# A change to a kernel

A Trainium2 kernel in Tile. Each change is traced through the code before it is run; then its result is given, and at the end why.

## The inputs

From the reference program:

~~~python
kernel_name = 'mk_seq_preln_d1_jaxref_r4_4589a2'
~~~

The reference program's inputs, by name, type and shape:

~~~text
L0_attn_hidden_states: float32 [4, 512, 512]
L0_attn_Wq: float32 [512, 1024]
L0_attn_Wk: float32 [512, 1024]
L0_attn_Wv: float32 [512, 2048]
L0_attn_Wg: float32 [512, 2048]
L0_attn_Ws: float32 [512, 1024]
L0_attn_Wo: float32 [2048, 512]
L0_attn_g_norm_weight: float32 [128]
L0_ffn_gate_w: float32 [512, 1536]
L0_ffn_up_w: float32 [512, 1536]
L0_ffn_down_w: float32 [1536, 512]
L0_ffn_gate_scale: float32 [1536]
L0_ffn_up_scale: float32 [1536]
L0_ffn_down_scale: float32 [512]
~~~

## The kernel

This version passes the check below.

~~~python
from contextlib import ExitStack
import concourse.bass as bass
import concourse.tile as tile
from concourse import mybir
from concourse._compat import with_exitstack
from concourse.masks import make_identity
F32 = mybir.dt.float32
I32 = mybir.dt.int32
AF = mybir.ActivationFunctionType
ALU = mybir.AluOpType
AX = mybir.AxisListType
P = 128
EPS = 1e-5
@with_exitstack
def kernel_body(
    ctx: ExitStack,
    tc: tile.TileContext,
    x: bass.AP,
    Wq: bass.AP,
    Wk: bass.AP,
    Wv: bass.AP,
    Wg: bass.AP,
    Ws: bass.AP,
    Wo: bass.AP,
    g_norm: bass.AP,
    gate_w: bass.AP,
    up_w: bass.AP,
    down_w: bass.AP,
    gate_scale: bass.AP,
    up_scale: bass.AP,
    down_scale: bass.AP,
    out: bass.AP,
):
    nc = tc.nc
    B, T, D = x.shape
    DK = M = 64
    DV = 128
    H = Wq.shape[1] // DK
    FF = gate_w.shape[1]
    NT = T // P
    KC = D // P
    HG = 2
    NG = H // HG
    HM = HG * M
    HV = HG * DV
    FC = 3
    NFC = FF // P
    NFG = NFC // FC
    QSCALE = DK ** -0.5
    const = ctx.enter_context(tc.tile_pool(name="const", bufs=1))
    resid = ctx.enter_context(tc.tile_pool(name="resid", bufs=1))
    wpool = ctx.enter_context(tc.tile_pool(name="wpool", bufs=2))
    one = ctx.enter_context(tc.tile_pool(name="one", bufs=1))
    two = ctx.enter_context(tc.tile_pool(name="two", bufs=2))
    ps = ctx.enter_context(tc.tile_pool(name="ps", bufs=2, space=bass.MemoryType.PSUM))
    ps1 = ctx.enter_context(tc.tile_pool(name="ps1", bufs=1, space=bass.MemoryType.PSUM))
    x1 = [resid.tile([P, NT, D], F32, tag=f"x1_{b}", name=f"x1_{b}") for b in range(B)]
    def load_x(b, split):
        src = x[b].rearrange("(n p) d -> p n d", p=P)
        if split:
            for n in range(NT):
                nc.sync.dma_start(x1[b][:, n, :], src[:, n, :])
        else:
            nc.sync.dma_start(x1[b], src)
    WCOLS = max(3 * KC * HM + 2 * KC * HV + HG * D, 2 * KC * FC * P + FC * D)
    def cut(w, start, chunks, width):
        return w[:, start : start + chunks * width].rearrange("p (c n) -> p c n", c=chunks)
    def load_attn_weights(g):
        w = wpool.tile([P, WCOLS], F32, tag="w", name=f"wa_{g}")
        v, at = {}, 0
        for nm, src, width in (("s", Ws, HM), ("q", Wq, HM), ("k", Wk, HM), ("v", Wv, HV), ("g", Wg, HV)):
            v[nm] = cut(w, at, KC, width)
            at += KC * width
            nc.sync.dma_start(
                v[nm], src[:, g * width : (g + 1) * width].rearrange("(c p) n -> p c n", p=P)
            )
        v["o"] = cut(w, at, HG, D)
        nc.sync.dma_start(v["o"], Wo[g * HV : (g + 1) * HV, :].rearrange("(c p) n -> p c n", p=P))
        return v
    def load_ffn_weights(j):
        w = wpool.tile([P, WCOLS], F32, tag="w", name=f"wf_{j}")
        width = FC * P
        v, at = {"all": w}, 0
        for nm, src in (("gate", gate_w), ("up", up_w)):
            v[nm] = cut(w, at, KC, width)
            at += KC * width
            nc.sync.dma_start(
                v[nm], src[:, j * width : (j + 1) * width].rearrange("(c p) n -> p c n", p=P)
            )
        v["down"] = cut(w, at, FC, D)
        nc.sync.dma_start(
            v["down"], down_w[j * width : (j + 1) * width, :].rearrange("(c p) n -> p c n", p=P)
        )
        return v
    aw = {}
    load_x(0, True)
    aw[0] = load_attn_weights(0)
    for b in range(1, B):
        load_x(b, False)
    aw[1] = load_attn_weights(1)
    ident = const.tile([P, P], F32, tag="ident", name="ident")
    make_identity(nc, ident)
    tri = const.tile([P, P], F32, tag="tri", name="tri")
    nc.gpsimd.memset(tri, 1.0)
    nc.gpsimd.affine_select(
        out=tri,
        in_=tri,
        compare_op=ALU.is_ge,
        fill=0.0,
        base=0,
        pattern=[[1, P]],
        channel_multiplier=-1,
    )
    dsc = const.tile([P, D], F32, tag="dsc", name="dsc")
    nc.gpsimd.dma_start(dsc, down_scale.partition_broadcast(P))
    NS = 2 * NFC + 1
    srow = const.tile([NS, P], F32, tag="srow", name="srow")
    nc.gpsimd.dma_start(srow[0:NFC, :], gate_scale.rearrange("(c p) -> c p", p=P))
    nc.gpsimd.dma_start(srow[NFC : 2 * NFC, :], up_scale.rearrange("(c p) -> c p", p=P))
    nc.gpsimd.dma_start(srow[2 * NFC : NS, :], g_norm.rearrange("(c p) -> c p", p=P))
    scol = const.tile([P, NS], F32, tag="scol", name="scol")
    pt = ps.tile([P, 512], F32, tag="tr", name="ps_scol")
    nc.tensor.transpose(pt[:, :NS], srow, ident[:NS, :NS])
    nc.vector.tensor_copy(scol, pt[:, :NS])
    gwh = const.tile([P, 1], F32, tag="gwh", name="gwh")
    nc.vector.tensor_scalar_mul(gwh, scol[:, 2 * NFC : NS], 0.5)
    bd = const.tile([P, HM], F32, tag="bd", name="bd")
    bd2 = const.tile([P, HV], F32, tag="bd2", name="bd2")
    for t, width in ((bd, M), (bd2, DV)):
        nc.gpsimd.memset(t, 0.0)
        for h in range(HG):
            nc.gpsimd.memset(t[h * M : (h + 1) * M, h * width : (h + 1) * width], 1.0)
    mhalf = const.tile([P, NT * HG], F32, tag="mhalf", name="mhalf")
    nc.gpsimd.memset(mhalf, -0.5)
    xnT = [None] * B
    def layernorm_T(b, which):
        src = x1[b]
        dst = resid.tile([P, KC, T], F32, tag=f"xnT_{b}", name=f"xnT{which}_{b}")
        stats = two.tile([P, NT, 6], F32, tag="stats", name=f"stats{which}_{b}")
        mv = two.tile([P, NT, 2], F32, tag="mv", name=f"mv{which}_{b}")
        rstd = two.tile([P, NT], F32, tag="rstd", name=f"rstd{which}_{b}")
        for n in range(NT):
            nc.vector.bn_stats(stats[:, n, :], src[:, n, :])
            nc.vector.bn_aggr(mv[:, n, :], stats[:, n, :])
        nc.vector.tensor_scalar_add(rstd, mv[:, :, 1], EPS)
        nc.gpsimd.tensor_tensor(rstd, rstd, mhalf[:, :NT], ALU.pow)
        for n in range(NT):
            xn = two.tile([P, D], F32, tag="xn", name=f"xn{which}_{b}_{n}")
            nc.vector.tensor_scalar(
                xn, src[:, n, :], mv[:, n, 0:1], rstd[:, n : n + 1], ALU.subtract, ALU.mult
            )
            pt = ps.tile([P, KC, P], F32, tag="tr", name=f"ps_xn{which}_{b}_{n}")
            for c in range(KC):
                nc.tensor.transpose(pt[:, c, :], xn[:, c * P : (c + 1) * P], ident)
            nc.scalar.copy(dst[:, :, n * P : (n + 1) * P], pt)
        xnT[b] = dst
    def project_T(w, b, col0, name):
        pp = ps.tile([P, T], F32, tag="proj", name=name)
        for c in range(KC):
            nc.tensor.matmul(
                pp, w[:, c, col0 : col0 + P], xnT[b][:, c, :], start=(c == 0), stop=(c == KC - 1)
            )
        return pp
    def project_2(w, b, half, name):
        pp = ps.tile([P, 2, HV], F32, tag="proj", name=name)
        for r in range(2):
            n = 2 * half + r
            for c in range(KC):
                nc.tensor.matmul(
                    pp[:, r, :],
                    xnT[b][:, c, n * P : (n + 1) * P],
                    w[:, c, :],
                    start=(c == 0),
                    stop=(c == KC - 1),
                )
        return pp
    def transpose_4(src, name):
        pt = ps.tile([P, NT, P], F32, tag="tr", name=name)
        for n in range(NT):
            s = src[:, n, :] if len(src.shape) == 3 else src[:, n * P : (n + 1) * P]
            nc.tensor.transpose(pt[:, n, :], s, ident)
        return pt
    def diagonal_blocks(lT, rT, name):
        pa = [ps.tile([P, NT, P], F32, tag="att", name=f"ps_{name}_{h}") for h in range(HG)]
        for n in range(NT):
            cols = slice(n * P, (n + 1) * P)
            for h in range(HG):
                rows = slice(h * M, (h + 1) * M)
                nc.tensor.matmul(pa[h][:, n, :], lT[rows, cols], rT[rows, cols], start=True, stop=True)
        blocks = []
        for h in range(HG):
            a = two.tile([P, NT, P], F32, tag=f"a{h}", name=f"{name}_{h}")
            nc.vector.tensor_tensor(a, pa[h], tri.unsqueeze(1).to_broadcast([P, NT, P]), ALU.mult)
            blocks.append(a)
        return blocks
    def read_out(po, lT, state, blocks, src, width):
        for n in range(NT):
            cols = slice(n * P, (n + 1) * P)
            if n:
                nc.tensor.matmul(po[:, n, :], lT[:, cols], state[:, n - 1, :], start=True, stop=False)
            for h in range(HG):
                part = slice(h * width, (h + 1) * width)
                nc.tensor.matmul(
                    po[:, n, part],
                    blocks[h][:, n, :],
                    src[:, n, part],
                    start=(n == 0),
                    stop=(n == 0 or h == HG - 1),
                )
    def add_up(state):
        for n in range(1, NT - 1):
            nc.gpsimd.tensor_tensor(state[:, n, :], state[:, n - 1, :], state[:, n, :], ALU.add)
    NH = NT * HG
    def attention_unit(g, b, before):
        u = f"{g}_{b}"
        w = aw[g]
        pp = project_T(w["s"], b, 0, f"ps_s_{u}")
        st = one.tile([P, T], F32, tag="st", name=f"st_{u}")
        nc.vector.tensor_scalar(st, pp, 32.0, -32.0, ALU.min, ALU.max)
        eT = two.tile([P, T], F32, tag="eT", name=f"eT_{u}")
        nc.scalar.activation(eT, st, AF.Exp)
        pp = project_T(w["k"], b, 0, f"ps_k_{u}")
        kT = two.tile([P, T], F32, tag="kT", name=f"kT_{u}")
        nc.scalar.copy(kT, pp)
        rzT = one.tile([P, T], F32, tag="rzT", name=f"rzT_{u}")
        nc.vector.tensor_tensor_scan(rzT, eT, eT, 0.0, ALU.add, ALU.max)
        nc.vector.reciprocal(rzT, rzT)
        pp = project_T(w["q"], b, 0, f"ps_q_{u}")
        qT = two.tile([P, T], F32, tag="qT", name=f"qT_{u}")
        nc.scalar.mul(qT, pp, QSCALE)
        if before is not None:
            oT = transpose_output(*before)
        pt = transpose_4(eT, f"ps_e_{u}")
        e = one.tile([P, NT, HM], F32, tag="e", name=f"e_{u}")
        nc.vector.tensor_copy(e, pt)
        pt = transpose_4(kT, f"ps_kn_{u}")
        kn = one.tile([P, NT, HM], F32, tag="kn", name=f"kn_{u}")
        nc.scalar.copy(kn, pt)
        v = two.tile([P, NT, HV], F32, tag="v", name=f"v_{u}")
        pp = project_2(w["v"], b, 0, f"ps_v_{u}_0")
        nc.scalar.copy(v[:, 0:2, :], pp)
        pt = transpose_4(rzT, f"ps_rz_{u}")
        rz = one.tile([P, NT, HM], F32, tag="rz", name=f"rz_{u}")
        nc.scalar.copy(rz, pt)
        pt = ps.tile([P, NT, P], F32, tag="tr", name=f"ps_sk_{u}")
        for n in range(NT - 1):
            nc.tensor.matmul(pt[:, n, :], kn[:, n, :], e[:, n, :], start=True, stop=True)
        sk = two.tile([P, NT - 1, HM], F32, tag="sk", name=f"sk_{u}")
        nc.vector.tensor_tensor(
            sk, pt[:, : NT - 1, :], bd.unsqueeze(1).to_broadcast([P, NT - 1, HM]), ALU.mult
        )
        add_up(sk)
        a = diagonal_blocks(kT, qT, f"a_{u}")
        pp = project_2(w["v"], b, 1, f"ps_v_{u}_1")
        nc.scalar.copy(v[:, 2:4, :], pp)
        pok = ps1.tile([P, NT, HM], F32, tag="acc", name=f"ps_ok_{u}")
        read_out(pok, qT, sk, a, e, M)
        ok = one.tile([P, NH, M], F32, tag="ok", name=f"ok_{u}")
        nc.vector.tensor_tensor(
            ok,
            pok.rearrange("p n (h m) -> p (n h) m", m=M),
            rz.rearrange("p n (h m) -> p (n h) m", m=M),
            ALU.mult,
        )
        mx = two.tile([P, NH], F32, tag="mx", name=f"mx_{u}")
        nc.vector.tensor_reduce(mx, ok, AX.X, ALU.max)
        nc.vector.tensor_tensor(ok, ok, mx.unsqueeze(2).to_broadcast([P, NH, M]), ALU.subtract)
        nc.scalar.activation(ok, ok, AF.Exp)
        sm = two.tile([P, NH], F32, tag="sm", name=f"sm_{u}")
        nc.vector.tensor_reduce(sm, ok, AX.X, ALU.add)
        sg = two.tile([P, NT, HV], F32, tag="sg", name=f"sg_{u}")
        def gate(half):
            pp = project_2(w["g"], b, half, f"ps_g_{u}_{half}")
            th = two.tile([P, 2, HV], F32, tag="ez", name=f"th_{u}_{half}")
            nc.scalar.activation(th, pp, AF.Tanh, scale=0.5)
            nc.vector.scalar_tensor_tensor(
                sg[:, 2 * half : 2 * half + 2, :], th, 1.0, pp, ALU.add, ALU.mult
            )
        gate(0)
        pt = transpose_4(ok.rearrange("p (n h) m -> p n (h m)", h=HG), f"ps_w_{u}")
        wT = one.tile([P, T], F32, tag="wT", name=f"wT_{u}")
        nc.vector.tensor_tensor(wT, pt.rearrange("p n t -> p (n t)"), rzT, ALU.mult)
        gate(1)
        bb = diagonal_blocks(eT, wT, f"b_{u}")
        sv = one.tile([P, NT - 1, HV], F32, tag="sv", name=f"sv_{u}")
        for n0, n1 in ((0, 2), (2, 3)):
            pt = ps.tile([P, 2, HV], F32, tag="tr", name=f"ps_sv_{u}_{n0}")
            for n in range(n0, n1):
                nc.tensor.matmul(pt[:, n - n0, :], e[:, n, :], v[:, n, :], start=True, stop=True)
            nc.vector.tensor_tensor(
                sv[:, n0:n1, :],
                pt[:, : n1 - n0, :],
                bd2.unsqueeze(1).to_broadcast([P, n1 - n0, HV]),
                ALU.mult,
            )
        add_up(sv)
        if before is not None:
            project_output(before[0], before[1], oT)
        po = ps1.tile([P, NT, HV], F32, tag="acc", name=f"ps_ov_{u}")
        read_out(po, wT, sv, bb, v, DV)
        sq = one.tile([P, NT, HV], F32, tag="sq", name=f"sq_{u}")
        for half in range(2):
            nc.scalar.activation(
                sq[:, 2 * half : 2 * half + 2, :], po[:, 2 * half : 2 * half + 2, :], AF.Square
            )
        rs = two.tile([P, NH], F32, tag="rs", name=f"rs_{u}")
        nc.vector.tensor_reduce(rs, sq.rearrange("p n (h v) -> p (n h) v", v=DV), AX.X, ALU.add)
        nc.vector.scalar_tensor_tensor(sm, sm, EPS, sm, ALU.mult, ALU.mult)
        nc.vector.scalar_tensor_tensor(rs, rs, 1.0 / DV, sm, ALU.mult, ALU.add)
        nc.gpsimd.tensor_tensor(rs, rs, mhalf, ALU.pow)
        og = two.tile([P, NT, HV], F32, tag="og", name=f"og_{u}")
        nc.vector.tensor_tensor(
            og.rearrange("p n (h v) -> p (n h) v", v=DV),
            po.rearrange("p n (h v) -> p (n h) v", v=DV),
            rs.unsqueeze(2).to_broadcast([P, NH, DV]),
            ALU.mult,
        )
        nc.gpsimd.tensor_tensor(og, og, sg, ALU.mult)
        return g, b, og
    def transpose_output(g, b, og):
        u = f"{g}_{b}"
        oT = one.tile([P, HG, T], F32, tag="oT", name=f"oT_{u}")
        for h in range(HG):
            pt = transpose_4(og[:, :, h * DV : (h + 1) * DV], f"ps_oT_{u}_{h}")
            nc.scalar.activation(oT[:, h, :], pt.rearrange("p n t -> p (n t)"), AF.Copy, scale=gwh)
        return oT
    def project_output(g, b, oT):
        u = f"{g}_{b}"
        for n in range(NT):
            pp = ps.tile([P, D], F32, tag="proj", name=f"ps_o_{u}_{n}")
            for h in range(HG):
                nc.tensor.matmul(
                    pp,
                    oT[:, h, n * P : (n + 1) * P],
                    aw[g]["o"][:, h, :],
                    start=(h == 0),
                    stop=(h == HG - 1),
                )
            nc.vector.tensor_tensor(x1[b][:, n, :], x1[b][:, n, :], pp, ALU.add)
        if b == B - 1:
            if g + 2 < NG:
                aw[g + 2] = load_attn_weights(g + 2)
            else:
                j = g + 2 - NG
                fw[j] = load_ffn_weights(j)
    QW = WCOLS // 6
    QMAX = 464.0
    BIG = 3.0e38
    def quantize(fw, j, pieces):
        for k in pieces:
            w = fw["all"][:, k * QW : (k + 1) * QW]
            a = one.tile([P, QW], F32, tag="qa", name=f"qa_{j}_{k}")
            t = one.tile([P, QW], F32, tag="qt", name=f"qt_{j}_{k}")
            nc.vector.tensor_scalar(
                t.bitcast(I32), w.bitcast(I32), 0x7FFFFFFF, None, ALU.bitwise_and
            )
            nc.vector.tensor_scalar(
                a.bitcast(I32), w.bitcast(I32), 0x7F800000, None, ALU.bitwise_and
            )
            nc.vector.tensor_scalar(t, t, QMAX, BIG, ALU.is_gt, ALU.mult)
            nc.vector.scalar_tensor_tensor(a, a, 2.0 ** -6, t, ALU.max, ALU.max)
            nc.vector.scalar_tensor_tensor(t, a, 1.5 * 2.0 ** 20, w, ALU.mult, ALU.add)
            nc.vector.scalar_tensor_tensor(w, a, -1.5 * 2.0 ** 20, t, ALU.mult, ALU.add)
    def ffn_up(j, b, fw):
        h = two.tile([P, FC, T], F32, tag="h", name=f"h_{j}_{b}")
        for f in range(FC):
            u = f"{j}_{b}_{f}"
            fc = j * FC + f
            gs = scol[:, fc : fc + 1]
            us = scol[:, NFC + fc : NFC + fc + 1]
            pg = project_T(fw["gate"], b, f * P, f"ps_fg_{u}")
            sig = two.tile([P, T], F32, tag="ez", name=f"sig_{u}")
            nc.scalar.activation(sig, pg, AF.Sigmoid, scale=gs)
            nc.vector.scalar_tensor_tensor(sig, pg, gs, sig, ALU.mult, ALU.mult)
            pu = project_T(fw["up"], b, f * P, f"ps_fu_{u}")
            nc.vector.scalar_tensor_tensor(h[:, f, :], pu, us, sig, ALU.mult, ALU.mult)
        return h
    def ffn_down(j, b, fw, h):
        for n in range(NT):
            u = f"{j}_{b}_{n}"
            pd = ps.tile([P, D], F32, tag="att", name=f"ps_fd_{u}")
            for f in range(FC):
                nc.tensor.matmul(
                    pd,
                    h[:, f, n * P : (n + 1) * P],
                    fw["down"][:, f, :],
                    start=(f == 0),
                    stop=(f == FC - 1),
                )
            y = two.tile([P, D], F32, tag="y", name=f"y_{u}")
            nc.vector.tensor_tensor(y, pd, dsc, ALU.mult)
            nc.gpsimd.tensor_tensor(x1[b][:, n, :], x1[b][:, n, :], y, ALU.add)
            if j == NFG - 1:
                nc.sync.dma_start(out[b, n * P : (n + 1) * P, :], x1[b][:, n, :])
    fw = {}
    with tc.manual_schedule(engines={mybir.EngineType.PE}):
        layernorm_T(0, 1)
        before = None
        for g in range(NG):
            for b in range(B):
                after = before
                before = attention_unit(g, b, before)
                if g == 0 and b + 1 < B:
                    layernorm_T(b + 1, 1)
                if after is not None and after[0] == NG - 1:
                    layernorm_T(after[1], 2)
                if g == NG - 1 and 0 < b < B - 1:
                    quantize(fw[0], 0, range(3 * (b - 1), 3 * b))
        prev = None
        for j in range(NFG):
            for b in range(B):
                h = ffn_up(j, b, fw[j])
                if before is not None:
                    project_output(before[0], before[1], transpose_output(*before))
                    layernorm_T(before[1], 2)
                    before = None
                if prev is not None:
                    ffn_down(*prev)
                    pj, pb = prev[:2]
                    if pb == B - 1 and pj + 2 < NFG:
                        fw[pj + 2] = load_ffn_weights(pj + 2)
                if b and j + 1 < NFG:
                    quantize(fw[j + 1], j + 1, range(2 * (b - 1), 2 * b))
                prev = (j, b, fw[j], h)
        ffn_down(*prev)
_INS = [
    "L0_attn_hidden_states",
    "L0_attn_Wq",
    "L0_attn_Wk",
    "L0_attn_Wv",
    "L0_attn_Wg",
    "L0_attn_Ws",
    "L0_attn_Wo",
    "L0_attn_g_norm_weight",
    "L0_ffn_gate_w",
    "L0_ffn_up_w",
    "L0_ffn_down_w",
    "L0_ffn_gate_scale",
    "L0_ffn_up_scale",
    "L0_ffn_down_scale",
]
_OUTS = [((4, 512, 512), "float32")]
def kernel(**inputs):
    import numpy as _np
    import concourse.bacc as _bacc
    import concourse.tile as _tile
    from concourse import mybir as _mybir
    from concourse.bass_utils import run_bass_kernel_spmd as _run
    nc = _bacc.Bacc("TRN2", target_bir_lowering=False, num_devices=1)
    arrays, args = {}, []
    for name in _INS:
        a = _np.ascontiguousarray(inputs[name])
        arrays[f"in_{name}_dram"] = a
        args.append(nc.dram_tensor(f"in_{name}_dram", a.shape, _mybir.dt.from_np(a.dtype), kind="ExternalInput").ap())
    for i, (shape, dtype) in enumerate(_OUTS):
        dt = _mybir.dt.from_np(_np.dtype(dtype))
        args.append(nc.dram_tensor(f"out_{i}_dram", shape, dt, kind="ExternalOutput").ap())
    with _tile.TileContext(nc) as tc:
        kernel_body(tc, *args)
    r = _run(nc, [arrays], core_ids=[0])
    got = tuple(r.results[0][f"out_{i}_dram"] for i in range(len(_OUTS)))
    return got[0]
~~~

## The check

Each version is built for the chip and then run in the instruction-level simulator with its race detector on. The run must end, and the outputs must be finite and agree with the reference within bounds. A version can fail by a data race, a semaphore race, a deadlock, NaN or inf, wrong values, a read of memory that it has not written, or a refusal by the build. The simulator fills memory that was never written with NaN and refuses most reads of bytes that still belong to an earlier tile. Tile gives a tile its slot at its first write; tiles of one tag take their slots in the order in which the code first writes them, while other ready work may be reordered; a deadlock over slots is found when the kernel is built.

## Change 1, to the kernel above

~~~diff
--- before.py
+++ after.py
@@ -5,6 +5,7 @@
 from concourse._compat import with_exitstack
 from concourse.masks import make_identity
 F32 = mybir.dt.float32
+F32R = mybir.dt.float32r
 I32 = mybir.dt.int32
 AF = mybir.ActivationFunctionType
 ALU = mybir.AluOpType
@@ -62,7 +63,7 @@
                 nc.sync.dma_start(x1[b][:, n, :], src[:, n, :])
         else:
             nc.sync.dma_start(x1[b], src)
-    WCOLS = max(3 * KC * HM + 2 * KC * HV + HG * D, 2 * KC * FC * P + FC * D)
+    WCOLS = 3 * KC * HM + 2 * KC * HV + HG * D
     def cut(w, start, chunks, width):
         return w[:, start : start + chunks * width].rearrange("p (c n) -> p c n", c=chunks)
     def load_attn_weights(g):
@@ -77,20 +78,26 @@
         v["o"] = cut(w, at, HG, D)
         nc.sync.dma_start(v["o"], Wo[g * HV : (g + 1) * HV, :].rearrange("(c p) n -> p c n", p=P))
         return v
-    def load_ffn_weights(j):
-        w = wpool.tile([P, WCOLS], F32, tag="w", name=f"wf_{j}")
+    FCOLS = 2 * KC * FC * P + FC * D
+    QW = FCOLS // 6
+    def ffn_weights(j):
+        w = wpool.tile([P, FCOLS], F32R, tag="w", name=f"wf_{j}")
         width = FC * P
-        v, at = {"all": w}, 0
+        v = {"gate": cut(w, 0, KC, width), "up": cut(w, KC * width, KC, width)}
+        v["down"] = cut(w, 2 * KC * width, FC, D)
+        cols = slice(j * width, (j + 1) * width)
+        v["pieces"] = []
         for nm, src in (("gate", gate_w), ("up", up_w)):
-            v[nm] = cut(w, at, KC, width)
-            at += KC * width
-            nc.sync.dma_start(
-                v[nm], src[:, j * width : (j + 1) * width].rearrange("(c p) n -> p c n", p=P)
-            )
-        v["down"] = cut(w, at, FC, D)
-        nc.sync.dma_start(
-            v["down"], down_w[j * width : (j + 1) * width, :].rearrange("(c p) n -> p c n", p=P)
-        )
+            for half in range(2):
+                rows = src[half * 2 * P : (half + 1) * 2 * P, cols]
+                v["pieces"].append(
+                    (rows.rearrange("(c p) n -> p c n", p=P), v[nm][:, 2 * half : 2 * half + 2, :])
+                )
+        for half in range(2):
+            part = slice(half * D // 2, (half + 1) * D // 2)
+            v["pieces"].append(
+                (down_w[cols, part].rearrange("(c p) n -> p c n", p=P), v["down"][:, :, part])
+            )
         return v
     aw = {}
     load_x(0, True)
@@ -133,9 +140,12 @@
     mhalf = const.tile([P, NT * HG], F32, tag="mhalf", name="mhalf")
     nc.gpsimd.memset(mhalf, -0.5)
     xnT = [None] * B
+    xlo = [None] * B
     def layernorm_T(b, which):
         src = x1[b]
-        dst = resid.tile([P, KC, T], F32, tag=f"xnT_{b}", name=f"xnT{which}_{b}")
+        split = which == 2
+        dst = resid.tile([P, KC, T], F32R if split else F32, tag=f"xnT_{b}", name=f"xnT{which}_{b}")
+        low = resid.tile([P, KC, T], F32R, tag=f"xlo_{b}", name=f"xlo_{b}") if split else None
         stats = two.tile([P, NT, 6], F32, tag="stats", name=f"stats{which}_{b}")
         mv = two.tile([P, NT, 2], F32, tag="mv", name=f"mv{which}_{b}")
         rstd = two.tile([P, NT], F32, tag="rstd", name=f"rstd{which}_{b}")
@@ -152,8 +162,13 @@
             pt = ps.tile([P, KC, P], F32, tag="tr", name=f"ps_xn{which}_{b}_{n}")
             for c in range(KC):
                 nc.tensor.transpose(pt[:, c, :], xn[:, c * P : (c + 1) * P], ident)
-            nc.scalar.copy(dst[:, :, n * P : (n + 1) * P], pt)
-        xnT[b] = dst
+            cols = slice(n * P, (n + 1) * P)
+            nc.scalar.copy(dst[:, :, cols], pt)
+            if split:
+                nc.vector.tensor_tensor(
+                    low[:, :, cols], pt, dst[:, :, cols].bitcast(F32), ALU.subtract
+                )
+        xnT[b], xlo[b] = dst, low
     def project_T(w, b, col0, name):
         pp = ps.tile([P, T], F32, tag="proj", name=name)
         for c in range(KC):
@@ -189,7 +204,7 @@
                 nc.tensor.matmul(pa[h][:, n, :], lT[rows, cols], rT[rows, cols], start=True, stop=True)
         blocks = []
         for h in range(HG):
-            a = two.tile([P, NT, P], F32, tag=f"a{h}", name=f"{name}_{h}")
+            a = one.tile([P, NT, P], F32, tag=f"a{h}", name=f"{name}_{h}")
             nc.vector.tensor_tensor(a, pa[h], tri.unsqueeze(1).to_broadcast([P, NT, P]), ALU.mult)
             blocks.append(a)
         return blocks
@@ -217,16 +232,16 @@
         pp = project_T(w["s"], b, 0, f"ps_s_{u}")
         st = one.tile([P, T], F32, tag="st", name=f"st_{u}")
         nc.vector.tensor_scalar(st, pp, 32.0, -32.0, ALU.min, ALU.max)
-        eT = two.tile([P, T], F32, tag="eT", name=f"eT_{u}")
+        eT = one.tile([P, T], F32, tag="eT", name=f"eT_{u}")
         nc.scalar.activation(eT, st, AF.Exp)
         pp = project_T(w["k"], b, 0, f"ps_k_{u}")
-        kT = two.tile([P, T], F32, tag="kT", name=f"kT_{u}")
+        kT = one.tile([P, T], F32, tag="kT", name=f"kT_{u}")
         nc.scalar.copy(kT, pp)
         rzT = one.tile([P, T], F32, tag="rzT", name=f"rzT_{u}")
         nc.vector.tensor_tensor_scan(rzT, eT, eT, 0.0, ALU.add, ALU.max)
         nc.vector.reciprocal(rzT, rzT)
         pp = project_T(w["q"], b, 0, f"ps_q_{u}")
-        qT = two.tile([P, T], F32, tag="qT", name=f"qT_{u}")
+        qT = one.tile([P, T], F32, tag="qT", name=f"qT_{u}")
         nc.scalar.mul(qT, pp, QSCALE)
         if before is not None:
             oT = transpose_output(*before)
@@ -236,7 +251,7 @@
         pt = transpose_4(kT, f"ps_kn_{u}")
         kn = one.tile([P, NT, HM], F32, tag="kn", name=f"kn_{u}")
         nc.scalar.copy(kn, pt)
-        v = two.tile([P, NT, HV], F32, tag="v", name=f"v_{u}")
+        v = one.tile([P, NT, HV], F32, tag="v", name=f"v_{u}")
         pp = project_2(w["v"], b, 0, f"ps_v_{u}_0")
         nc.scalar.copy(v[:, 0:2, :], pp)
         pt = transpose_4(rzT, f"ps_rz_{u}")
@@ -245,7 +260,7 @@
         pt = ps.tile([P, NT, P], F32, tag="tr", name=f"ps_sk_{u}")
         for n in range(NT - 1):
             nc.tensor.matmul(pt[:, n, :], kn[:, n, :], e[:, n, :], start=True, stop=True)
-        sk = two.tile([P, NT - 1, HM], F32, tag="sk", name=f"sk_{u}")
+        sk = one.tile([P, NT - 1, HM], F32, tag="sk", name=f"sk_{u}")
         nc.vector.tensor_tensor(
             sk, pt[:, : NT - 1, :], bd.unsqueeze(1).to_broadcast([P, NT - 1, HM]), ALU.mult
         )
@@ -268,7 +283,7 @@
         nc.scalar.activation(ok, ok, AF.Exp)
         sm = two.tile([P, NH], F32, tag="sm", name=f"sm_{u}")
         nc.vector.tensor_reduce(sm, ok, AX.X, ALU.add)
-        sg = two.tile([P, NT, HV], F32, tag="sg", name=f"sg_{u}")
+        sg = one.tile([P, NT, HV], F32, tag="sg", name=f"sg_{u}")
         def gate(half):
             pp = project_2(w["g"], b, half, f"ps_g_{u}_{half}")
             th = two.tile([P, 2, HV], F32, tag="ez", name=f"th_{u}_{half}")
@@ -298,17 +313,16 @@
             project_output(before[0], before[1], oT)
         po = ps1.tile([P, NT, HV], F32, tag="acc", name=f"ps_ov_{u}")
         read_out(po, wT, sv, bb, v, DV)
-        sq = one.tile([P, NT, HV], F32, tag="sq", name=f"sq_{u}")
+        og = one.tile([P, NT, HV], F32, tag="og", name=f"og_{u}")
         for half in range(2):
             nc.scalar.activation(
-                sq[:, 2 * half : 2 * half + 2, :], po[:, 2 * half : 2 * half + 2, :], AF.Square
+                og[:, 2 * half : 2 * half + 2, :], po[:, 2 * half : 2 * half + 2, :], AF.Square
             )
         rs = two.tile([P, NH], F32, tag="rs", name=f"rs_{u}")
-        nc.vector.tensor_reduce(rs, sq.rearrange("p n (h v) -> p (n h) v", v=DV), AX.X, ALU.add)
+        nc.vector.tensor_reduce(rs, og.rearrange("p n (h v) -> p (n h) v", v=DV), AX.X, ALU.add)
         nc.vector.scalar_tensor_tensor(sm, sm, EPS, sm, ALU.mult, ALU.mult)
         nc.vector.scalar_tensor_tensor(rs, rs, 1.0 / DV, sm, ALU.mult, ALU.add)
         nc.gpsimd.tensor_tensor(rs, rs, mhalf, ALU.pow)
-        og = two.tile([P, NT, HV], F32, tag="og", name=f"og_{u}")
         nc.vector.tensor_tensor(
             og.rearrange("p n (h v) -> p (n h) v", v=DV),
             po.rearrange("p n (h v) -> p (n h) v", v=DV),
@@ -342,15 +356,17 @@
                 aw[g + 2] = load_attn_weights(g + 2)
             else:
                 j = g + 2 - NG
-                fw[j] = load_ffn_weights(j)
-    QW = WCOLS // 6
+                fw[j] = ffn_weights(j)
     QMAX = 464.0
     BIG = 3.0e38
     def quantize(fw, j, pieces):
         for k in pieces:
-            w = fw["all"][:, k * QW : (k + 1) * QW]
-            a = one.tile([P, QW], F32, tag="qa", name=f"qa_{j}_{k}")
-            t = one.tile([P, QW], F32, tag="qt", name=f"qt_{j}_{k}")
+            src, dst = fw["pieces"][k]
+            shape = list(dst.shape)
+            w = two.tile(shape, F32, tag="qw", name=f"qw_{j}_{k}")
+            nc.sync.dma_start(w, src)
+            a = one.tile(shape, F32, tag="qa", name=f"qa_{j}_{k}")
+            t = one.tile(shape, F32, tag="qt", name=f"qt_{j}_{k}")
             nc.vector.tensor_scalar(
                 t.bitcast(I32), w.bitcast(I32), 0x7FFFFFFF, None, ALU.bitwise_and
             )
@@ -360,33 +376,53 @@
             nc.vector.tensor_scalar(t, t, QMAX, BIG, ALU.is_gt, ALU.mult)
             nc.vector.scalar_tensor_tensor(a, a, 2.0 ** -6, t, ALU.max, ALU.max)
             nc.vector.scalar_tensor_tensor(t, a, 1.5 * 2.0 ** 20, w, ALU.mult, ALU.add)
-            nc.vector.scalar_tensor_tensor(w, a, -1.5 * 2.0 ** 20, t, ALU.mult, ALU.add)
+            nc.vector.scalar_tensor_tensor(dst, a, -1.5 * 2.0 ** 20, t, ALU.mult, ALU.add)
+    def project_split(w, b, col0, name):
+        pp = ps.tile([P, T], F32, tag="proj", name=name)
+        for c in range(KC):
+            for x in (xnT[b], xlo[b]):
+                nc.tensor.matmul(
+                    pp,
+                    w[:, c, col0 : col0 + P],
+                    x[:, c, :],
+                    start=(c == 0 and x is xnT[b]),
+                    stop=(c == KC - 1 and x is xlo[b]),
+                )
+        return pp
+    HOME = (("st", "rzT", "e", "wT", "eT", "kT"), ("kn", "rz", "ok", "qT", "a0", "a1"))
     def ffn_up(j, b, fw):
-        h = two.tile([P, FC, T], F32, tag="h", name=f"h_{j}_{b}")
+        home = HOME[(j * B + b) % 2]
+        parts = []
         for f in range(FC):
             u = f"{j}_{b}_{f}"
             fc = j * FC + f
             gs = scol[:, fc : fc + 1]
             us = scol[:, NFC + fc : NFC + fc + 1]
-            pg = project_T(fw["gate"], b, f * P, f"ps_fg_{u}")
-            sig = two.tile([P, T], F32, tag="ez", name=f"sig_{u}")
-            nc.scalar.activation(sig, pg, AF.Sigmoid, scale=gs)
-            nc.vector.scalar_tensor_tensor(sig, pg, gs, sig, ALU.mult, ALU.mult)
-            pu = project_T(fw["up"], b, f * P, f"ps_fu_{u}")
-            nc.vector.scalar_tensor_tensor(h[:, f, :], pu, us, sig, ALU.mult, ALU.mult)
-        return h
-    def ffn_down(j, b, fw, h):
+            pg = project_split(fw["gate"], b, f * P, f"ps_fg_{u}")
+            act = two.tile([P, T], F32, tag="ez", name=f"act_{u}")
+            nc.scalar.activation(act, pg, AF.Silu, scale=gs)
+            pu = project_split(fw["up"], b, f * P, f"ps_fu_{u}")
+            h = two.tile([P, T], F32, tag="h", name=f"h_{u}")
+            nc.vector.scalar_tensor_tensor(h, pu, us, act, ALU.mult, ALU.mult)
+            hi = one.tile([P, T], F32R, tag=home[f], name=f"hi_{u}")
+            nc.scalar.copy(hi, h)
+            lo = one.tile([P, T], F32R, tag=home[FC + f], name=f"lo_{u}")
+            nc.gpsimd.tensor_tensor(lo, h, hi.bitcast(F32), ALU.subtract)
+            parts.append((hi, lo))
+        return parts
+    def ffn_down(j, b, fw, parts):
         for n in range(NT):
             u = f"{j}_{b}_{n}"
             pd = ps.tile([P, D], F32, tag="att", name=f"ps_fd_{u}")
             for f in range(FC):
-                nc.tensor.matmul(
-                    pd,
-                    h[:, f, n * P : (n + 1) * P],
-                    fw["down"][:, f, :],
-                    start=(f == 0),
-                    stop=(f == FC - 1),
-                )
+                for k in range(2):
+                    nc.tensor.matmul(
+                        pd,
+                        parts[f][k][:, n * P : (n + 1) * P],
+                        fw["down"][:, f, :],
+                        start=(f == 0 and k == 0),
+                        stop=(f == FC - 1 and k == 1),
+                    )
             y = two.tile([P, D], F32, tag="y", name=f"y_{u}")
             nc.vector.tensor_tensor(y, pd, dsc, ALU.mult)
             nc.gpsimd.tensor_tensor(x1[b][:, n, :], x1[b][:, n, :], y, ALU.add)
@@ -418,7 +454,7 @@
                     ffn_down(*prev)
                     pj, pb = prev[:2]
                     if pb == B - 1 and pj + 2 < NFG:
-                        fw[pj + 2] = load_ffn_weights(pj + 2)
+                        fw[pj + 2] = ffn_weights(pj + 2)
                 if b and j + 1 < NFG:
                     quantize(fw[j + 1], j + 1, range(2 * (b - 1), 2 * b))
                 prev = (j, b, fw[j], h)
~~~

### Trace

1. Hunks in order.
- `F32R` alias is added. `WCOLS` keeps only its attention term.
- `load_ffn_weights` becomes `ffn_weights`: tag "w", `[P, FCOLS]` in F32R, no DMA, six (source, destination) pieces.
- `layernorm_T`: for `which == 2`, `xnT_{b}` becomes F32R and a new resid tag `xlo_{b}` holds the remainder.
- Tags a0, a1, eT, kT, qT, v, sk, sg, og move from `two` to `one`. Tag sq goes; og holds the squares first.
- `quantize`: new two-buffer tag qw filled by DMA; qa and qt take 3-D shapes; the result goes to `dst`.
- `project_split` is new: eight matmuls per PSUM tile.
- `ffn_up`: Silu, h shrinks to `[P, T]`, hi and lo use the `HOME` tags of `one`. `ffn_down`: six matmuls per tile.

2. Constants. The output is (4, 512, 512), so B=4, T=512, D=512, NT=4, KC=4, HM=128, HV=256. `WCOLS` = 3·4·128 + 2·4·256 + 2·512 = 4608. `FCOLS` = 2·4·3·128 + 3·512 = 4608. Dropping the max alters nothing; each "w" slot stays 18432 bytes.

3. Do the six pieces cover the tile? Gate and up halves are rows 0:256 and 256:512, destination chunks 0:2 and 2:4, 2·384 = 768 columns each. For down, `half * D // 2` gives 0 and 256, then 256 and 512: 3·256 = 768 columns each. The sum is 6·768 = 4608, so every column is written. Source and destination shapes agree: [128,2,384] and [128,3,256].

4. Are the pieces written before the matmuls? `fw[0]` is made in `project_output(NG-2, 3)`, reached inside unit (NG-1, 0). `quantize` then runs at b=1 with range(0,3) and at b=2 with range(3,6). `fw[1]` is made during j=0, b=0, and filled at b=1, 2, 3 with pieces 0-1, 2-3, 4-5. `fw[2]` is made after `ffn_down` of (0,3), so its slot's last reader is already issued. All fills precede `ffn_up(j, 0, fw[j])`.

5. Could the `HOME` tags deadlock? Unit (0,0) takes st, rzT, e, wT, eT, kT; their last attention readers are in the final unit, before the FFN. Unit (0,1) takes kn, rz, ok, qT, a0, a1. `ffn_down` of (0,0) is issued after `ffn_up` of (0,1) and before `ffn_up` of (0,2), which takes the first set again. Middle and last trips alternate the same way, so no first write needs a reader that lies behind it.

6. Single-buffered attention tags: og of one unit is read by `transpose_output(*before)` early in the next unit, while the next og is first written at its end. sg is last read in the `og, sg` product, and the next sg comes in `gate(0)` of the following unit. eT, kT, qT, v and sk are read only inside their own unit. Tile's dependencies close these. og as square buffer: the reduce reads it, then the product overwrites it; `po` is still the product's source.

7. Numerics. Every operand of `project_split` is F32R on both sides. The remainder `pt - dst` is taken on VectorE with one PSUM input; `lo` is taken on GpSimd from two SBUF tiles, so no GpSimd operand is in PSUM. Quantized weights keep three mantissa bits (1.5·2^20·a has spacing a/8). Silu(gs·pg) equals the old gs·pg·sigmoid. `start` is true only at c=0 with `xnT`, one group per bank. The Trainium skill does not say how many mantissa bits F32R keeps; the hi/lo split targets that loss.

8. Does SBUF still hold everything? The moves to `one` look like payment for `xlo`. Per partition, before the change:
- resid: 4·8192 + 4·8192 = 65536. wpool: 2·18432 = 36864.
- const: ident 512, tri 512, dsc 2048, srow 512, bd 512, bd2 1024 = 5120, plus the small scol, gwh (4) and mhalf (32). scol depends on FF; it is about 100 bytes for a dozen chunks. About 5256.
- one: seven tags of 2048 = 14336, sv 3072, oT 4096, sq 4096, qa 3072, qt 3072 = 31744.
- two: stats, mv, rstd, mx, sm, rs = 240; xn 2048; eT, kT, qT 6144; v 4096; a0, a1 4096; sk 1536; ez 2048; sg 4096; og 4096; h 6144; y 2048 = 36592, doubled 73184.
- Sum: 212584. The Trainium skill's SBUF page gives about 208 KiB usable (224 less 16 of descriptor scratch), 212992 bytes. The passing version had roughly 400 bytes free.

9. After the change:
- resid: 65536 + 4·8192 for `xlo_0..3` = 98304. wpool 36864. const about 5256.
- one: twelve tags of 2048 (st, rzT, e, kn, rz, ok, wT, a0, a1, eT, kT, qT) = 24576; sv 3072, oT 4096, v 4096, sk 1536, sg 4096, og 4096, qa 3072, qt 3072 = 27136; together 51712.
- two: 240 + xn 2048 + ez 2048 + y 2048 + h 2048 + qw 3072 = 11504, doubled 23008.
- Sum: 98304 + 36864 + 5256 + 51712 + 23008 = 215144.

10. Cross-check by differences. Freed: the nine moved tags 4096 + 6144 + 4096 + 1536 + 4096 + 4096 = 24064, sq 4096, h from 12288 to 4096 = 8192; 36352 in all. Added: xlo 32768, qw 2·3072 = 6144; 38912 in all. Net growth is 2560, and 212584 + 2560 = 215144, which is 2152 over 212992. Is any pool closed early to give room back? All go through `ctx.enter_context`, so they live together to the end, and `xlo` keeps its own four tags. Leaving out const's small tiles altogether saves only about 136 bytes, which does not rescue the sum.

11. Weighing. Ordering, slot reuse, coverage and accumulation all close. The space sum does not: the growth of 2560 bytes exceeds the few hundred left, on every schedule, and is met at allocation before anything runs. The remaining doubt is the exact usable size, given only as approximate. The forecast is a refusal by the build for lack of SBUF.

Verdict before the run: the build refuses it (chance of passing: 12 in 100).

### Result

The version was refused by the build.

~~~text
ValueError: Not enough space for pool "two" with 22.5 kb per partition, max_allocated=0 in MemoryType.SB. There was 20.15625 kb per partition left
  Pool allocated at kernel.py:55
  line 495, in kernel: kernel_body(tc, *args)
~~~

## Trying a fix

Steps 9 and 10 found this: step 9's 23008 bytes for `two`, padded to 32-byte multiples, are the message's 22.5 kb (23040); 20.15625 kb (20640) remained, so 2400 bytes are missing. Single-buffering `qw`, which the change added, releases 3072 net and touches no matmul path.

~~~diff
--- before.py
+++ after.py
@@ -364,5 +364,5 @@
             src, dst = fw["pieces"][k]
             shape = list(dst.shape)
-            w = two.tile(shape, F32, tag="qw", name=f"qw_{j}_{k}")
+            w = one.tile(shape, F32, tag="qw", name=f"qw_{j}_{k}")
             nc.sync.dma_start(w, src)
             a = one.tile(shape, F32, tag="qa", name=f"qa_{j}_{k}")
~~~

Pool `one` grows by 3072, leaving 17568 bytes for `two`, whose need falls to 16896; 672 bytes stay free. Each piece's DMA now waits for the previous piece's last `scalar_tensor_tensor`, which depends on nothing later, so no slot cycle arises. What remains is whatever the refusal hid: F32R outputs and matmuls, tags shared across dtypes, `AF.Silu`, and the accuracy of the split. These outweigh the space risk. Chance of passing: 77 in 100.

The patched version passed the check.

The run confirms that the space now suffices and that nothing the refusal hid fails the check; the patched version was not run on a chip. The patch cures the fault. It gives up the second `qw` buffer, so a piece's load can no longer overlap the operations that read the previous piece's `w`. The last of these is the `scalar_tensor_tensor` that writes `t`. The text before the run named the last `scalar_tensor_tensor`, which is false: that one reads `a` and `t` and writes `dst`, so the DMA need not wait for it. By the same count, single-buffering both `h` and `y` would free 4096 bytes; `h` alone would free too little.

## Why change 1 failed

All pools stay open together through `ctx.enter_context`, so their sizes add, with each tile padded and multiplied by its buffers. That is from the code and the pool rules; the limit comes from the message. Before the change no `xlo` tiles existed, and the kernel fitted with 160 bytes to spare. The net growth of 2560 exceeded that, although nine tags had been moved to one buffer.

On a chip. The build refuses this version, so no program exists and nothing reaches a chip.

The trace in hindsight. The forecast was right. Steps 9 and 10 decided it, with the net growth of 2560 exact.

Step 8, "stats, mv, rstd, mx, sm, rs = 240", is false: with the 32-byte padding rstd takes 32, so the sum is 256 and the doubled total 73216, not 73184. Step 8's "roughly 400 bytes free" is false: the message implies 160. Step 9's "doubled 23008" is false for the same reason as step 8's 240. Step 10's "2152 over" is false: the shortage is 2400. Step 10's "about 136 bytes" for const's small tiles is too low as well: gwh and mhalf take 32 bytes each, and scol's 100 or so bytes pad to 128, which makes about 192. Step 11's "the few hundred left" is false too, since 160 were left.

The sums 212584 and 215144 in steps 8 and 9 carry the same missing padding. The const total in step 8 counts gwh at 4 bytes where the padding makes 32. The message gives the room left for "two" but does not print the usable size that step 11 doubted.

The patched version's pass bears out what steps 3 to 7 argued about coverage, order and numerics as far as the check reaches.

To carry over. When a change adds resident tiles to a kernel whose pools all stay open, pad each tag's largest tile to a multiple of 32 bytes, multiply by bufs, and add up every pool before and after; whatever the change frees, by any means, must be at least what it adds, less the spare room.
